# A change to a kernel

A Trainium2 kernel in raw Bass. Each change is traced through the code before it is run; then its result is given, and at the end why.

## The inputs

From the reference program:

~~~python
kernel_name = 'mk_adaln_attn_ffn_d1_seqx_r8_7fd052'
~~~

The reference program's inputs, by name, type and shape:

~~~text
x: float32 [8, 128, 256]
itok_B_0_6: int32 [8]
itok_Bx257_0_4111: int32 [8, 257]
itok_B_37_3939: int32 [8]
L0_cond_W: float32 [256, 256]
L0_cond_A: float32 [8, 16, 256]
L0_cond_Bm: float32 [8, 256, 16]
L0_cond_scalings: float32 [8]
L0_attn_W_in: float32 [8224, 256]
L0_attn_W_out: float32 [256, 2048]
L0_attn_gamma: float32 [2048]
L0_attn_beta: float32 [2048]
L0_attn_D: float32 [32, 64]
L0_cond2_Wq: float32 [256, 256]
L0_cond2_Wk: float32 [128, 256]
L0_cond2_Wv: float32 [128, 256]
L0_cond2_Wo: float32 [256, 256]
L0_cond2_q_norm_scale: float32 [32]
L0_cond2_k_norm_scale: float32 [32]
L0_cond2_k_blocks: float32 [4112, 4, 16, 32]
L0_cond2_v_blocks: float32 [4112, 4, 16, 32]
L0_ffn_w1: float32 [1024, 256]
L0_ffn_w2: float32 [256, 1024]
~~~

## The kernel

This version passes the check below. Parts that the changes do not touch are left out, as marked.

~~~python
from contextlib import ExitStack
import concourse.bass as bass
from concourse import mybir
F32 = mybir.dt.float32
F32R = mybir.dt.float32r
BF16 = mybir.dt.bfloat16
I32 = mybir.dt.int32
ALU = mybir.AluOpType
ACT = mybir.ActivationFunctionType
AX = mybir.AxisListType
P = 128
B, T, DM = 8, 128, 256
TOK = B * T
HALF = TOK // 2
KD = DM // P
H, HP = 32, 64
DI = H * HP
NG = 8
GH = H // NG
GW = GH * HP
FT = DI // P
RANK_ALL = 128
AH, AG, HD = 8, 4, 32
QK = (AH + AG) * HD
KV = 2 * AG * HD
NBLK, BLK = 257, 16
# ... lines 27 to 32 stand in the diff
MAGIC = 12582912.0
NEG = -1.0e30
SM_SCALE = 1.0 / 16.0
TWO_PI = 6.283185307179586
TURN = (6.28125, 0.0019350051879882812, 3.019916050561733e-07)
PI_SAFE = 3.1415925
SKIP = 4096.0
C_ID, C_EYE, C_JM, C_INV, C_P, C_AD, C_TAB, C_GRP, C_N = 0, 128, 1152, 1408, 1424, 1425, 1426, 1434, 1438
# ... lines 41 to 43 left out
    def next(self):
        self.k += 1
        return self.now()
# ... lines 47 to 53 left out
def build(nc, d, out):
    ctx = ExitStack()
    with ctx:
        def sb(name, shape, dt=F32, where=ctx):
            return where.enter_context(nc.sbuf_tensor(name, shape, dt))
# ... lines 59 to 67 left out
        inv_freq = con[:, C_INV:C_INV + 16]
# ... lines 69 to 72 left out
        y_all = sb("y_all", [P, B, DI])
        woutT = sb("woutT", [P, FT, DM])
        gam = sb("gam", [P, 2, FT])
        ones = sb("ones", [P, P])
# ... lines 77 to 79 left out
        pos = sb("pos", [P, 2, B])
# ... lines 81 to 84 left out
        offf = sb("offf", [P, 2, B])
        slotf = sb("slotf", [P, 2, B])
        taddr = sb("taddr", [P, 2, B], I32)
        blk = sb("blk", [P, 2, B], I32)
        blkf = sb("blkf", [P, 2, B])
        key = sb("key", [P, 2, B])
        keyi = sb("keyi", [P, 2, B], I32)
        win = sb("win", [P, 2, B])
# ... lines 93 to 98 stand in the diff
        s_wa, s_alog, s_dec, s_dec0, s_decd = sem("s_wa"), sem("s_alog"), sem("s_dec"), sem("s_dec0"), sem("s_decd")
        s_wbc_in, s_wxz_in = sem("s_wbc_in"), sem("s_wxz_in")
# ... lines 101 to 103 left out
        s_dec_in, s_scan = sem("s_dec_in"), sem("s_scan")
        s_cb, s_g, s_y, s_y_free, s_gate = sem("s_cb"), sem("s_g"), sem("s_y"), sem("s_y_free"), sem("s_gate")
        s_dve, s_xd = sem("s_dve"), sem("s_xd")
        s_taddr, s_blk, s_key, s_keyd, s_keyrow = sem("s_taddr"), sem("s_blk"), sem("s_key"), sem("s_keyd"), sem("s_keyrow")
        s_old, s_win, s_newd = sem("s_old"), sem("s_win"), [sem("s_newd0"), sem("s_newd1")]
        s_kv = [sem(f"s_kv{b}") for b in range(B)]
        s_xtok = [sem("s_xtok0"), sem("s_xtok1")]
        s_w1in, s_w2in, s_wqkv, s_wo_in, s_nrow = sem("s_w1in"), sem("s_w2in"), sem("s_wqkv"), sem("s_wo_in"), sem("s_nrow")
        s_ones, s_betaw, s_betac, s_gamma = sem("s_ones"), sem("s_betaw"), sem("s_betac"), sem("s_gamma")
        s_wss, s_wsum, s_wms, s_wsqrt, s_wq = sem("s_wss"), sem("s_wsum"), sem("s_wms"), sem("s_wsqrt"), sem("s_wq")
        s_qall = sem("s_qall")
        s_ang, s_sin = sem("s_ang"), sem("s_sin")
        s_var, s_std, s_rstd, s_yn = sem("s_var"), sem("s_std"), sem("s_rstd"), sem("s_yn")
        s_tr, s_tr_act, s_tr_dve = sem("s_tr"), sem("s_tr_act"), sem("s_tr_dve")
        s_wout, s_x1, s_x1t, s_x1e = sem("s_wout"), sem("s_x1"), sem("s_x1t"), sem("s_x1e")
        s_qkv, s_sq, s_v, s_msq, s_rms, s_qn, s_rot, s_qk = (sem("s_qkv"), sem("s_sq"), sem("s_v"), sem("s_msq"), sem("s_rms"),
                                                            sem("s_qn"), sem("s_rot"), sem("s_qk"))
# ... lines 121 to 126 left out
        bank = ctx.enter_context(nc.psum_tensor("bank", [P, 8, 512], F32))
        phase1 = ExitStack()
# ... lines 129 to 144 stand in the diff
        th = sb1("th", [P, 2, GW])
        sz = sb1("sz", [P, 2, GW])
        xd = sb1("xd", [P, 2, GW])
        ysum = sb1("ysum", [P, 2, GW])
        zero = sb1("zero", [P, KD])
        d_row = sb1("d_row", [P, DI])
        y_flat = y_all[:].rearrange("p b f -> p (b f)")
        xT = y_flat[:, 0:2048].rearrange("p (k n) -> p k n", k=KD)
        xam = y_flat[:, 2048:3072]
        wcT = y_flat[:, 3072:3584].rearrange("p (k n) -> p k n", k=KD)
        aT = y_flat[:, 3584:3840].rearrange("p (k n) -> p k n", k=KD)
        bT = y_flat[:, 3840:4096]
        wa = y_flat[:, 4096:4352].rearrange("p (k n) -> p k n", k=KD)
        ea = y_flat[0:H, 4352:5376].rearrange("p (b t) -> p b t", b=B)
        decT = y_flat[0:H, 5376:6400].rearrange("p (b t) -> p b t", b=B)
        adi = sb1("adi", [P, B], I32)
        adf = sb1("adf", [P, B])
        scal = sb1("scal", [P, 1])
        amask = sb1("amask", [P, B])
        wa_hi = sb1("wa_hi", [P, KD, P], F32R)
        wa_lo = sb1("wa_lo", [P, KD, P], F32R)
# ... lines 166 to 177 stand in the diff
        wqkv = sb("wqkv", [P, KD, 512])
        woT = sb("woT", [P, KD, DM])
        nrow = sb("nrow", [P, 2, HD])
        rbuf = sb("rbuf", [P, 4 * 2 * QK])
        ang = rbuf[:, 0:128].rearrange("p (b i) -> p b i", b=B)
        kk, ks, r1, r2, r3, rc = (rbuf[:, 128 + 256 * q:384 + 256 * q].rearrange("p (a b i) -> p a b i", a=2, b=B)
                                  for q in range(6))
        trig = sb("trig", [P, 2, B, 16])
        rot = sb("rot", [P, 2, B, 2, 2, 16])
        sq, qn, tsin, tcos = (rbuf[:, 2 * QK * q:2 * QK * (q + 1)].rearrange("p (s n) -> p s n", s=2) for q in range(4))
# ... lines 188 to 193 left out
        kv_old = sb("kv_old", [P, B, KV])
# ... lines 195 to 214 left out
        w2q = sb("w2q", [P, FFT, DM], BF16)
        wss = sb("wss", [P, 2])
        wms = sb("wms", [P, 2])
        wsq = sb("wsq", [P, 2])
# ... lines 219 to 223 left out
        xqT = y_flat[:, 2048:2304].bitcast(BF16).rearrange("p (s k n) -> p s k n", s=2, k=KD)
        gq = fbuf[:, 0:1024].bitcast(BF16).rearrange("p (s n) -> p s n", s=2)
        gqT = fbuf[:, 1024:2048].bitcast(BF16).rearrange("p (s n) -> p s n", s=2)
        o_out = y_flat[:, 2304:2816].rearrange("p (s n) -> p s n", s=2)
        ao_sb = y_flat[:, 2816:3328].rearrange("p (s n) -> p s n", s=2)
        hid = y_flat[:, 8192:10240].rearrange("p (s n) -> p s n", s=2)
        gr = y_flat[:, 10240:11264]
# ... lines 231 to 237 stand in the diff
            eng.wait_ge(s_gate, NG * B + 2)
            eng.wait_ge(s_xz_act, NG * B * 2)
            eng.wait_ge(s_wxz, NG)
        @block.sync
        def _(sp):
# ... lines 243 to 254 left out
            sp.dma_start(woutT[:], d["woutT"]).then_inc(s_mid, 16)
            sp.dma_start(gam[:], d["gam"]).then_inc(s_mid, 16)
# ... lines 257 to 259 left out
            sp.dma_start(dec_b[:], dec_d[0:GH].rearrange("h b t -> h (b t)").partition_broadcast(P)).then_inc(s_dec_in, 16)
            with sp.Fori(1, NG) as g:
                sp.wait_ge(s_wbc, g)
                sp.dma_start(wbc[:], d["wbc"][bass.ds(g, 1)].rearrange("o p k n -> (o p) k n")).then_inc(s_wbc_in, 16)
                sp.wait_ge(s_wxz, g)
                sp.dma_start(wxz[:], d["wxz"][bass.ds(g, 1)].rearrange("o p k n -> (o p) k n")).then_inc(s_wxz_in, 16)
                sp.wait_ge(s_scan, g * GH)
                sp.dma_start(dec_b[:], dec_d[bass.ds(g * GH, GH)].rearrange("h b t -> h (b t)").partition_broadcast(P)).then_inc(s_dec_in, 16)
# ... lines 268 to 277 stand in the diff
                sp.dma_start(key_d.rearrange("b t -> t b"), key[:, 1, :]).then_inc(s_keyd, 16)
            sp.wait_ge(s_keyd, 16)
            sp.dma_start(keyrow[:], key_d.rearrange("b t -> (b t)").partition_broadcast(P)).then_inc(s_keyrow, 16)
            sp.dma_start(woT[:], d["woT"]).then_inc(s_wo_in, 16)
            for n in range(B):
# ... lines 283 to 287 left out
                sp.dma_start(new_d[n * T:(n + 1) * T, :], kvrow[:, n % 2, :]).then_inc(s_newd[n % 2], 16)
# ... lines 289 to 294 left out
        def _(pool):
            nc.gpsimd.memset(zero[:], 0.0).then_inc(s_zero, 1)
            pool.wait_ge(s_zero, 1)
            with pool.Fori(0, NG) as g:
                pool.wait_ge(s_wbc_in, g * 16 + 16)
                pool.wait_ge(s_proj, g * 16 + 8)
                nc.gpsimd.tensor_tensor(wbc_hi[:], wbc[:], zero[:].unsqueeze(2).broadcast_to([P, KD, 512]), ALU.add).then_inc(s_hi, 1)
                pool.wait_ge(s_hi, g * 2 + 1)
                nc.gpsimd.tensor_tensor(wbc_lo[:], wbc[:], wbc_hi[:].bitcast(F32), ALU.subtract).then_inc(s_wbc, 1)
                pool.wait_ge(s_wxz_in, g * 16 + 16)
                pool.wait_ge(s_proj, g * 16 + 16)
# ... lines 306 to 329 stand in the diff
                    pool.wait_ge(s_qk, 2 * n - 2)
                for t, dst in enumerate((tsin, tcos)):
                    for a, (lo, heads) in enumerate(((0, AH), (AH * HD, AG))):
                        nc.gpsimd.tensor_tensor(
                            dst[:, s, lo:lo + heads * HD].rearrange("p (h e) -> p h e", e=HD),
                            qn[:, s, lo:lo + heads * HD].rearrange("p (h e) -> p h e", e=HD),
                            rot[:, t, n, a, :, :].rearrange("p u i -> p (u i)").unsqueeze(1).broadcast_to([P, heads, HD]),
                            ALU.mult).then_inc(s_rot, 1)
            pool.wait_ge(s_win, 1)
            pool.wait_ge(s_newd[0], 16 * B // 2)
# ... lines 340 to 345 stand in the diff
                                                 bounds_check=TOK - 1, oob_is_err=False).then_inc(s_kv[b], 16)
            for b in range(3):
                written(b)
            for n in range(B):
# ... lines 350 to 352 left out
                nc.gpsimd.tensor_tensor(qz[:, n % 2, :, :], kqT[:, n % 2, 2 * P:4 * P].unsqueeze(1).broadcast_to([P, AG, 2 * P]),
                                        group_rows.unsqueeze(2).broadcast_to([P, AG, 2 * P]), ALU.mult).then_inc(s_qz, 1)
# ... lines 355 to 357 left out
        def _(act):
            for u in range(4):
                m, half = u % 2, u // 2
                act.wait_ge(s_h0, u + 1)
                nc.scalar.copy(h0hi[:, m, half * HALF:(half + 1) * HALF], bank[:, 2 + u, :]).then_inc(s_h0hi, 1)
# ... lines 363 to 370 left out
            act.wait_ge(s_betaw, 1)
            nc.scalar.copy(betaw[:], bank[0:1, 4, 0:DM]).then_inc(s_betac, 1)
            with act.Fori(0, NG) as g:
# ... lines 374 to 377 left out
                for b in range(B):
                    act.wait_ge(s_y, g * B + b + 1)
                    act.wait_ge(s_xz_free, g * B + b + 7)
# ... lines 381 to 396 stand in the diff
                if n >= 2:
                    act.wait_ge(s_tr, 4 * n - 4)
                act.wait_ge(s_rstd, n + 1)
                nc.scalar.activation(nwt[:, n % 2, :], y_all[:, n, :], ACT.Identity, bias=nmr[:, n % 2:n % 2 + 1],
                                     scale=rstd[:, n % 2:n % 2 + 1]).then_inc(s_yn, 1)
            def squares(n):
# ... lines 403 to 406 left out
                    act.wait_ge(s_newd[s], 16 * (n // 2))
                nc.scalar.activation(sq[:, s, :], bank[:, 7, 0:QK], ACT.Square).then_inc(s_sq, 1)
# ... lines 409 to 418 stand in the diff
                        if n >= 2:
                            act.wait_ge(s_wout, n - 1)
                        nc.scalar.copy(tr[:, n % 2, q * 512:(q + 1) * 512], bank[:, q, :]).then_inc(s_tr_act, 1)
                if n >= 2:
# ... lines 423 to 431 stand in the diff
                act.wait_ge(s_nb, n + 1)
                if n >= 2:
                    act.wait_ge(s_o, 2 * n - 2)
                for h in range(AH):
                    sl = slice(h * NKEY, (h + 1) * NKEY)
                    nc.scalar.activation(nwt[:, s, sl], nwt[:, s, sl], ACT.Exp, bias=nb[:, s, h:h + 1], scale=SM_SCALE,
                                         accum_out=esum[:, s, h:h + 1]).then_inc(s_exp, 1)
# ... lines 439 to 443 left out
            act.wait_ge(s_yn, B)
# ... lines 445 to 447 left out
            for n in range(B + 3):
# ... lines 449 to 455 left out
                if 0 <= n - 1 < B:
# ... lines 457 to 459 left out
                    nc.scalar.copy(oT[:, 1 - s, :, :].rearrange("p k n -> p (k n)"), bank[:, 0, 0:DM]).then_inc(s_ote, 1)
# ... lines 461 to 482 left out
        def _(dve):
# ... lines 484 to 504 left out
            for u in range(4):
# ... lines 506 to 508 left out
                nc.vector.tensor_tensor(h0lo[:, m, sl], bank[:, 2 + u, :], h0hi[:, m, sl].bitcast(F32),
                                        ALU.subtract).then_inc(s_h0lo, 1)
# ... lines 511 to 515 left out
            nc.vector.tensor_scalar(pos[:, 0, :], kvf[:], pcol, -float(WIN), ALU.add, ALU.add).then_inc(s_dve, 1)
            step.next()
            nc.vector.tensor_scalar(pos[:, 1, :], kvf[:], pcol, None, ALU.add).then_inc(s_dve, 1)
            step.next()
            nc.vector.tensor_scalar(thr[:], kvf[:], -1.0, float(WIN), ALU.mult, ALU.add).then_inc(s_dve, 1)
# ... lines 521 to 523 left out
            nc.vector.tensor_scalar(posc[:], pos[:], 0.0, None, ALU.max).then_inc(s_dve, 1)
# ... lines 525 to 529 left out
            nc.vector.tensor_scalar(offi[:], posi[:], BLK - 1, None, ALU.bitwise_and).then_inc(s_dve, 1)
            dve.wait_ge(s_dve, step.next())
            nc.vector.tensor_copy(slotf[:], slot[:]).then_inc(s_dve, 1)
            step.next()
            nc.vector.tensor_copy(offf[:], offi[:]).then_inc(s_dve, 1)
# ... lines 535 to 541 stand in the diff
                    nc.vector.tensor_tensor_scan(decay[:, h, :], dec_b[:, h, :], eye, 0.0, ALU.mult, ALU.add).then_inc(s_scan, 1)
                def finish(b):
# ... lines 544 to 546 left out
                    nc.vector.tensor_tensor(ysum[:, s, :], bank[:, 6 + s, 0:GW], xd[:, s, :], ALU.add).then_inc(s_y_free, 1)
                    dve.wait_ge(s_xz_free, g * B + b + 9)
                    dve.wait_ge(s_y_free, g * B + b + 3)
                    nc.vector.scalar_tensor_tensor(
                        y_all[:, b, bass.ds(g * GW, GW)], ysum[:, s, :], 0.5, sz[:, s, :],
                        ALU.mult, ALU.mult).then_inc(s_gate, 1)
                for b in range(B):
                    s = b % 2
                    dve.wait_ge(s_y, g * B + b + 1)
                    if b == 0:
                        dve.wait_ge(s_scan, g * GH + GH)
                    dve.wait_ge(s_cb, g * B + b + 1)
                    nc.vector.tensor_tensor(
                        gT[:, s, :, :].rearrange("s (i e) t -> s e i t", e=2),
                        bank[:, 2 + 2 * s:4 + 2 * s, 0:256].rearrange("s e (i t) -> s e i t", t=T),
                        decay[:, :, b * T:(b + 1) * T].rearrange("s (i e) t -> s e i t", e=2),
                        ALU.mult).then_inc(s_g, 1)
                    dve.wait_ge(s_gate, g * B + b + 1)
                    dve.wait_ge(s_xz_act, g * 16 + b * 2 + 2)
                    nc.vector.tensor_tensor(xd[:, s, :], bank[:, b % 2, 0:GW], d_row[:, bass.ds(g * GW, GW)],
                                            ALU.mult).then_inc(s_xd, 1)
                    nc.vector.scalar_tensor_tensor(sz[:, s, :], th[:, s, :], 1.0, bank[:, b % 2, GW:2 * GW],
# ... lines 569 to 640 stand in the diff
                    dve.wait_ge(s_rms, n - 1)
                dve.wait_ge(s_sq, n + 1)
                nc.vector.tensor_reduce(ss[:, s, :], sq[:, s, :].rearrange("p (h e) -> p h e", e=HD), AX.X,
                                        ALU.add).then_inc(s_dve, 1)
                dve.wait_ge(s_dve, step.next())
                nc.vector.tensor_scalar(msq[:, s, :], ss[:, s, :], 1.0 / HD, RMS_EPS, ALU.mult, ALU.add).then_inc(s_msq, 1)
                dve.wait_ge(s_rms, n + 1)
                nc.vector.reciprocal(rinv[:, s, :], rms[:, s, :]).then_inc(s_dve, 1)
# ... lines 649 to 652 left out
                nc.vector.tensor_tensor(qn[:, s, :].rearrange("p (h e) -> p h e", e=HD),
                                        bank[:, 7, 0:QK].rearrange("p (h e) -> p h e", e=HD),
                                        rinv[:, s, :].unsqueeze(2).broadcast_to([P, AH + AG, HD]), ALU.mult).then_inc(s_qn, 1)
            def rotate(n):
# ... lines 657 to 664 left out
                for u, op in ((0, ALU.subtract), (1, ALU.add)):
# ... lines 666 to 668 left out
            def winner(hf, b):
                nc.vector.scalar_tensor_tensor(hit[:], keyrow[:], key[:, hf, b:b + 1], order[:], ALU.is_equal,
                                               ALU.mult).then_inc(s_dve, 1)
# ... lines 672 to 679 stand in the diff
                nc.vector.tensor_scalar(wr, wr, MAGIC, 1.0, ALU.subtract, ALU.min).then_inc(s_wq, 1)
                dve.wait_ge(s_wq, 3 * a + 2)
                nc.vector.tensor_scalar(q[:].rearrange("p k n -> p (k n)"), wr, -1.0, None, ALU.max).then_inc(s_wq, 1)
                dve.wait_ge(s_wq, 3 * a + 3)
            for n in range(B + 1):
# ... lines 685 to 690 left out
                if n:
                    dve.wait_ge(s_wout, n)
                    dve.wait_ge(s_xtok[(n - 1) % 2], 16 * ((n - 1) // 2 + 1))
                    nc.vector.tensor_tensor(x1[:, n - 1, :], bank[:, 4 + (n - 1) % 2, 0:DM], x_tok[:, (n - 1) % 2, :],
                                            ALU.add).then_inc(s_x1, 1)
# ... lines 696 to 704 stand in the diff
                    nc.vector.tensor_tensor(wn2[:], wn[:], wms[:], ALU.mult).then_inc(s_dve, 1)
                    dve.wait_ge(s_dve, step.next())
                    nc.vector.tensor_tensor(wn[:], wn2[:], wsq[:], ALU.add).then_inc(s_dve, 1)
                    dve.wait_ge(s_dve, step.next())
                    nc.vector.tensor_scalar(irms[:], wn[:], 0.5, None, ALU.mult).then_inc(s_dve, 1)
                    dve.wait_ge(s_dve, step.next())
# ... lines 711 to 730 stand in the diff
                s = n % 2
                if n >= 2:
                    dve.wait_ge(s_max, 8 * n - 8)
                nc.vector.tensor_scalar(maskb[:, s, :], jm, thr[:, n:n + 1], NEG, ALU.is_lt, ALU.mult).then_inc(s_dve, 1)
# ... lines 735 to 738 left out
                for h in range(AH):
                    dve.wait_ge(s_sc, 4 * n + h // 2 + 1)
                    nc.vector.tensor_tensor_reduce(
                        out=nwt[:, s, h * NKEY:(h + 1) * NKEY], in0=bank[:, 1 + h // 2, (h % 2) * NKEY:(h % 2 + 1) * NKEY],
                        in1=maskb[:, s, :], scale=1.0, scalar=NEG, op0=ALU.add, op1=ALU.max,
                        accum_out=mx[:, s, h:h + 1]).then_inc(s_max, 1)
# ... lines 745 to 747 left out
                nc.vector.tensor_scalar(nb[:, s, :], mx[:, s, :], -SM_SCALE, None, ALU.mult).then_inc(s_nb, 1)
            def quantised(src, dst, rounded, which, n, done):
                nc.vector.tensor_reduce(amax[:, which, n:n + 1], src, AX.X, ALU.max, apply_absolute_value=True).then_inc(s_dve, 1)
                dve.wait_ge(s_dve, step.next())
                nc.vector.tensor_scalar(amax[:, which, n:n + 1], amax[:, which, n:n + 1], Q_EPS, 1.0 / 127.0, ALU.max,
                                        ALU.mult).then_inc(s_dve, 1)
                dve.wait_ge(s_dve, step.next())
                nc.vector.reciprocal(qscale[:, which, n:n + 1], amax[:, which, n:n + 1]).then_inc(s_dve, 1)
                step.next()
                nc.vector.tensor_tensor(back[:, which, n:n + 1], amax[:, which, n:n + 1], irms[:, which:which + 1],
                                        ALU.mult).then_inc(s_dve, 1)
                dve.wait_ge(s_dve, step.next())
                nc.vector.tensor_scalar(rounded, src, qscale[:, which, n:n + 1], MAGIC, ALU.mult, ALU.add).then_inc(done, 1)
                dve.wait_ge(done, 2 * n + 1)
                nc.vector.tensor_scalar(dst, rounded, MAGIC, None, ALU.subtract).then_inc(done, 1)
            dve.wait_ge(s_yn, B)
            dve.wait_ge(s_x1, B)
            masked(0)
            for n in range(B + 3):
                s = n % 2
                if 0 <= n - 1 < B:
# ... lines 769 to 772 left out
                    nc.vector.reciprocal(ersum[:, t, :], esum[:, t, :]).then_inc(s_dve, 1)
# ... lines 774 to 780 left out
                    for c in range(2):
                        nc.vector.tensor_tensor(o_heads[:, c], pv_heads[:, c, c], sums[:, c].unsqueeze(3).broadcast_to([P, 2, 2, HD]),
# ... lines 783 to 788 stand in the diff
                        dve.wait_ge(s_xq, 2 * n - 4)
                    quantised(ao_sb[:, 1 - s, :], xq[:, n - 1, :], xr[:, 1 - s, :], 0, n - 1, s_xq)
# ... lines 791 to 803 left out
                if 0 <= n - 3 < B:
# ... lines 805 to 808 left out
                    nc.vector.scalar_tensor_tensor(o_out[:, t, :], bank[:, 0, 0:DM], back[:, 1, m:m + 1], x1[:, m, :],
                                                   ALU.mult, ALU.add).then_inc(s_fin, 1)
        @block.tensor
        def _(pe):
# ... lines 813 to 844 left out
            with pe.Fori(0, NG) as g:
# ... lines 846 to 867 left out
                for b in range(B):
# ... lines 869 to 875 left out
                    for k in range(KD):
                        nc.tensor.matmul(bank[:, b % 2, :], h0hi[:, k, ts], wxz_hi[:, k, :], start=k == 0, stop=False)
                        nc.tensor.matmul(bank[:, b % 2, :], h0hi[:, k, ts], wxz_lo[:, k, :], start=False, stop=False)
                        last = nc.tensor.matmul(bank[:, b % 2, :], h0lo[:, k, ts], wxz_hi[:, k, :], start=False, stop=k == KD - 1)
# ... lines 880 to 883 left out
                    for i in range(2):
                        for e in range(2):
                            rows = slice(e * HP, (e + 1) * HP)
                            last = nc.tensor.matmul(bank[:, 2 + 2 * s + e, i * T:(i + 1) * T],
                                                    bcT[rows, i, ts], bcT[rows, 2 + i, ts], start=True, stop=True)
                    last.then_inc(s_cb, 1)
# ... lines 890 to 896 stand in the diff
                    if n:
                        pe.wait_ge(s_tr_act, 2 * n) if q < 2 else pe.wait_ge(s_tr_dve, 2 * n)
                    for c in range(4 * q, 4 * q + 4):
                        last = nc.tensor.transpose(bank[:, q, (c % 4) * P:(c % 4 + 1) * P], nwt[:, n % 2, c * P:(c + 1) * P], ident)
                    last.then_inc(s_tr, 1)
            def project(n):
                s = n % 2
                pe.wait_ge(s_tr_act, 2 * n + 2)
# ... lines 905 to 911 stand in the diff
                nc.tensor.matmul(bank[:, 4 + s, 0:DM], ones[0:1, :], betaw[:], start=False, stop=True).then_inc(s_wout, 1)
            def qkv(n):
                pe.wait_ge(s_x1e, n + 1)
                if n:
                    pe.wait_ge(s_qn, n)
# ... lines 917 to 932 stand in the diff
                        pe.wait_ge(s_x1e, n - 1)
# ... lines 934 to 936 left out
                if n + 1 < B:
# ... lines 938 to 943 stand in the diff
                    pe.wait_ge(s_qn, B)
# ... lines 945 to 951 left out
                for c, src in enumerate((kv_old[:, n, 0:P], kv_new[:, n, 0:P], q_all[:, n, 0:P], q_all[:, n, P:2 * P])):
# ... lines 953 to 1048 left out
def _layout(i):
# ... lines 1050 to 1066 left out
    w_in = i["L0_attn_W_in"]
# ... lines 1068 to 1106 left out
~~~

## The check

Each version is built for the chip and then run in the instruction-level simulator with its race detector on. The run must end, and the outputs must be finite and agree with the reference within bounds. A version can fail by a data race, a semaphore race, a deadlock, NaN or inf, wrong values, a read of memory that it has not written, or a refusal by the build. The simulator fills memory that was never written with NaN and refuses most reads of bytes that still belong to an earlier tile. The race detector takes semaphore waits and drains, with what follows from them, as order. Queue order serves between TensorE's matmuls and transposes, except in the row-tile case below; on another engine it does not order a compute instruction's write after an earlier compute instruction's read, whatever the distance. It also counts as data races, when nothing orders them, two engines on one PSUM bank and 32-partition quadrant, reads included; two matmuls from different row tiles of one tiling mode into one bank and quadrant; and two Pool instructions in which different Q7 cores both read or both write the same 16 partitions, the cores being counted from each operand's start partition. A wait on an engine's compute instruction covers its earlier compute instructions. Most reads of SBUF or PSUM bytes last written under another tensor's name are refused, padding included.

## Change 1, to the kernel above

~~~diff
--- before.py
+++ after.py
@@ -27,6 +27,7 @@
 CACHE_ROWS = 16 * NBLK * BLK
 WIN = 128
 NKEY = 2 * WIN
+EARLY = 5
 FF = 1024
 FFT = FF // P
 LN_EPS, RMS_EPS, Q_EPS = 1e-5, 1e-6, 1e-5
@@ -93,6 +94,12 @@
         wz = sb("wz", [P, 2, B])
         wini = sb("wini", [P, 2, B], I32)
         thr = sb("thr", [P, B])
+        st = sb("st", [P, 2, 4, 6])
+        mv = sb("mv", [P, 2, 2])
+        var = sb("var", [P, 2])
+        std = sb("std", [P, 2])
+        rstd = sb("rstd", [P, 2])
+        nmr = sb("nmr", [P, 2])
         s_front, s_front2, s_con, s_mid, s_late = sem("s_front"), sem("s_front2"), sem("s_con"), sem("s_mid"), sem("s_late")
         s_xa, s_xam = sem("s_xa"), sem("s_xam")
         s_h0, s_h0hi, s_h0lo = sem("s_h0"), sem("s_h0hi"), sem("s_h0lo")
@@ -129,16 +136,16 @@
         ctx.enter_context(phase1)
         def sb1(name, shape, dt=F32):
             return sb(name, shape, dt, phase1)
-        h0hi = sb1("h0hi", [P, KD, TOK], F32R)
-        h0lo = sb1("h0lo", [P, KD, TOK], F32R)
+        dec_b = sb1("dec_b", [P, GH, B * T])
         wbc = sb1("wbc", [P, KD, 512])
         wxz = sb1("wxz", [P, KD, 512])
         wbc_hi = sb1("wbc_hi", [P, KD, 512], F32R)
         wbc_lo = sb1("wbc_lo", [P, KD, 512], F32R)
+        h0hi = sb1("h0hi", [P, KD, TOK], F32R)
+        h0lo = sb1("h0lo", [P, KD, TOK], F32R)
         wxz_hi = sb1("wxz_hi", [P, KD, 512], F32R)
         wxz_lo = sb1("wxz_lo", [P, KD, 512], F32R)
         bcT = sb1("bcT", [P, 4, TOK])
-        dec_b = sb1("dec_b", [P, GH, B * T])
         decay = sb1("decay", [P, GH, B * T])
         gT = sb1("gT", [P, 2, GH, T])
         x_sb = sb1("x_sb", [P, 2, GW])
@@ -166,12 +173,6 @@
         phase1.close()
         nwt = sb("nwt", [P, 2, DI])
         tr = sb("tr", [P, 2, DI])
-        st = sb("st", [P, 2, 4, 6])
-        mv = sb("mv", [P, 2, 2])
-        var = sb("var", [P, 2])
-        std = sb("std", [P, 2])
-        rstd = sb("rstd", [P, 2])
-        nmr = sb("nmr", [P, 2])
         x_tok = sb("x_tok", [P, 2, DM])
         x1 = sb("x1", [P, B, DM])
         x1T = sb("x1T", [P, 2, KD, P])
@@ -231,7 +232,7 @@
         qz = y_flat[:, 11264:13312].rearrange("p (s g n) -> p s g n", s=2, g=AG)
         w1 = kv_new[:].rearrange("p b n -> p (b n)")
         w2 = kv_old[:].rearrange("p b n -> p (b n)")
-        wr = rbuf[:, 1024:3072]
+        wr = y_flat[:, 0:2048]
         block = ctx.enter_context(nc.Block())
         def mixer_over(eng):
             eng.wait_ge(s_y, NG * B + 2)
@@ -268,10 +269,10 @@
             mixer_over(sp)
             for n in range(2):
                 sp.dma_start(x_tok[:, n, :], d["x"][n]).then_inc(s_xtok[n], 16)
+            sp.dma_start(wqkv[:], d["wqkv"]).then_inc(s_wqkv, 16)
             sp.dma_start(w1, d["w1"]).then_inc(s_w1in, 16)
             sp.dma_start(w2, d["w2"]).then_inc(s_w2in, 16)
             sp.dma_start(nrow[:].rearrange("p a n -> p (a n)"), d["nrow"].partition_broadcast(P)).then_inc(s_nrow, 16)
-            sp.dma_start(wqkv[:], d["wqkv"]).then_inc(s_wqkv, 16)
             sp.dma_start(order[:], d["order"].partition_broadcast(P)).then_inc(s_keyrow, 16)
             sp.wait_ge(s_key, 1)
             with nc.allow_non_contiguous_dma(reason="1024 words, once"):
@@ -306,24 +307,25 @@
                 nc.gpsimd.tensor_tensor(wxz_hi[:], wxz[:], zero[:].unsqueeze(2).broadcast_to([P, KD, 512]), ALU.add).then_inc(s_hi, 1)
                 pool.wait_ge(s_hi, g * 2 + 2)
                 nc.gpsimd.tensor_tensor(wxz_lo[:], wxz[:], wxz_hi[:].bitcast(F32), ALU.subtract).then_inc(s_wxz, 1)
+            pool.wait_ge(s_betaw, 1)
+            nc.gpsimd.tensor_tensor(woutT[:], woutT[:], gam[:, 0, :].unsqueeze(2).broadcast_to([P, FT, DM]),
+                                    ALU.mult).then_inc(s_gamma, 1)
             pool.wait_ge(s_taddr, 1)
             for hf in range(2):
                 for b in range(B):
                     nc.gpsimd.indirect_dma_start(blk[:, hf, b:b + 1], None, d["tables"],
                                                  bass.IndirectOffsetOnAxis(ap=taddr[:, hf, b:b + 1], axis=0),
                                                  bounds_check=B * NBLK - 1, oob_is_err=False).then_inc(s_blk, 16)
-            pool.wait_ge(s_betaw, 1)
-            nc.gpsimd.tensor_tensor(woutT[:], woutT[:], gam[:, 0, :].unsqueeze(2).broadcast_to([P, FT, DM]),
-                                    ALU.mult).then_inc(s_gamma, 1)
             mixer_over(pool)
-            pool.wait_ge(s_key, 1)
-            pool.wait_ge(s_wq, 6)
-            for b in range(B):
-                nc.gpsimd.indirect_dma_start(kv_old[:, b, :], None, d["cache"],
-                                             bass.IndirectOffsetOnAxis(ap=keyi[:, 0, b:b + 1], axis=0),
-                                             bounds_check=CACHE_ROWS - 1, oob_is_err=False).then_inc(s_old, 16)
             for n in range(B):
                 s = n % 2
+                if n == 2:
+                    pool.wait_ge(s_key, 1)
+                    pool.wait_ge(s_wq, 6)
+                    for b in range(B):
+                        nc.gpsimd.indirect_dma_start(kv_old[:, b, :], None, d["cache"],
+                                                     bass.IndirectOffsetOnAxis(ap=keyi[:, 0, b:b + 1], axis=0),
+                                                     bounds_check=CACHE_ROWS - 1, oob_is_err=False).then_inc(s_old, 16)
                 pool.wait_ge(s_qn, n + 1)
                 pool.wait_ge(s_sin, 1)
                 if n >= 2:
@@ -340,6 +342,10 @@
             pool.wait_ge(s_newd[1], 16 * B // 2)
             pool.wait_ge(s_old, 16 * B)
             def written(b):
+                if b == EARLY:
+                    pool.wait_ge(s_win, 2)
+                if b == B - 1:
+                    pool.wait_ge(s_win, 3)
                 for hf, dst in enumerate((kv_old, kv_new)):
                     nc.gpsimd.indirect_dma_start(dst[:, b, :], None, new_d,
                                                  bass.IndirectOffsetOnAxis(ap=wini[:, hf, b:b + 1], axis=0),
@@ -381,16 +387,6 @@
                     act.wait_ge(s_proj, g * 16 + b + 25)
                     nc.scalar.copy(x_sb[:, b % 2, :], bank[:, b % 2, 0:GW]).then_inc(s_xz_act, 1)
                     nc.scalar.activation(th[:, b % 2, :], bank[:, b % 2, GW:2 * GW], ACT.Tanh, scale=0.5).then_inc(s_xz_act, 1)
-            mixer_over(act)
-            act.wait_ge(s_ang, 1)
-            nc.scalar.activation(trig[:].rearrange("p a b i -> p (a b i)"), rc.rearrange("p a b i -> p (a b i)"),
-                                 ACT.Sin).then_inc(s_sin, 1)
-            act.wait_ge(s_sin, 1)
-            for a, (w, w_in) in enumerate(((w1, s_w1in), (w2, s_w2in))):
-                act.wait_ge(w_in, 16)
-                if a:
-                    act.wait_ge(s_wss, 1)
-                nc.scalar.activation(wr, w, ACT.Square, accum_out=wss[:, a:a + 1]).then_inc(s_wss, 1)
             def normed(n):
                 act.wait_ge(s_var, n + 1)
                 nc.scalar.activation(std[:, n % 2:n % 2 + 1], var[:, n % 2:n % 2 + 1], ACT.Sqrt).then_inc(s_std, 1)
@@ -409,10 +405,18 @@
                 nc.scalar.copy(kvrow[:, s, P:2 * P], bank[:, 7, QK:512]).then_inc(s_v, 1)
                 act.wait_ge(s_msq, n + 1)
                 nc.scalar.activation(rms[:, s, :], msq[:, s, :], ACT.Sqrt).then_inc(s_rms, 1)
+            def weights_squared():
+                for a, (w, w_in) in enumerate(((w1, s_w1in), (w2, s_w2in))):
+                    act.wait_ge(w_in, 16)
+                    if a:
+                        act.wait_ge(s_wss, 1)
+                    nc.scalar.activation(wr, w, ACT.Square, accum_out=wss[:, a:a + 1]).then_inc(s_wss, 1)
+            act.wait_ge(s_scan, NG * GH)
             normed(0)
-            act.wait_ge(s_wms, 1)
-            nc.scalar.activation(wsq[:], wms[:], ACT.Sqrt).then_inc(s_wsqrt, 1)
             for n in range(B + 1):
+                if n == 2:
+                    act.wait_ge(s_wms, 1)
+                    nc.scalar.activation(wsq[:], wms[:], ACT.Sqrt).then_inc(s_wsqrt, 1)
                 if n < B:
                     for q in range(2):
                         act.wait_ge(s_tr, 4 * n + q + 1)
@@ -423,9 +427,16 @@
                     squares(n - 2)
                 if n + 1 < B:
                     normed(n + 1)
+                if n == 0:
+                    act.wait_ge(s_ang, 1)
+                    nc.scalar.activation(trig[:].rearrange("p a b i -> p (a b i)"), rc.rearrange("p a b i -> p (a b i)"),
+                                         ACT.Sin).then_inc(s_sin, 1)
                 if n:
                     act.wait_ge(s_x1t, n)
                     nc.scalar.copy(x1T[:, (n - 1) % 2, :, :].rearrange("p k n -> p (k n)"), bank[:, 6, 0:DM]).then_inc(s_x1e, 1)
+                if n == 1:
+                    act.wait_ge(s_sin, 1)
+                    weights_squared()
             squares(B - 1)
             def exps(n):
                 s = n % 2
@@ -535,7 +546,27 @@
             dve.wait_ge(s_dve, step.next())
             nc.vector.tensor_tensor(taddr[:], slotf[:], table_of.unsqueeze(1).broadcast_to([P, 2, B]),
                                     ALU.add).then_inc(s_taddr, 1)
-            with dve.Fori(0, NG) as g:
+            def stats(n):
+                s = n % 2
+                if n >= 2:
+                    dve.wait_ge(s_std, n - 1)
+                for c in range(4):
+                    nc.vector.bn_stats(st[:, s, c, :], y_all[:, n, c * 512:(c + 1) * 512]).then_inc(s_dve, 1)
+                    v = step.next()
+                dve.wait_ge(s_dve, v)
+                nc.vector.bn_aggr(mv[:, s, :], st[:, s, :, :].rearrange("p c n -> p (c n)")).then_inc(s_dve, 1)
+                dve.wait_ge(s_dve, step.next())
+                nc.vector.tensor_scalar(var[:, s:s + 1], mv[:, s, 1:2], LN_EPS, None, ALU.add).then_inc(s_var, 1)
+            def invert(n):
+                s = n % 2
+                if n >= 2:
+                    dve.wait_ge(s_yn, n - 1)
+                dve.wait_ge(s_std, n + 1)
+                nc.vector.reciprocal(rstd[:, s:s + 1], std[:, s:s + 1]).then_inc(s_dve, 1)
+                dve.wait_ge(s_dve, step.next())
+                nc.vector.scalar_tensor_tensor(nmr[:, s:s + 1], mv[:, s, 0:1], -1.0, rstd[:, s:s + 1],
+                                               ALU.mult, ALU.mult).then_inc(s_rstd, 1)
+            def group(g, beside=lambda b: None):
                 dve.wait_ge(s_dec_in, g * 16 + 16)
                 dve.wait_ge(s_g, g * B + 2)
                 for h in range(GH):
@@ -569,72 +600,63 @@
                                                    ALU.add, ALU.mult).then_inc(s_xz_free, 1)
                     if b:
                         finish(b - 1)
+                    beside(b)
                 finish(B - 1)
+            with dve.Fori(0, NG - 1) as g:
+                group(g)
+            def early(b):
+                if b in (2, 4):
+                    dve.wait_ge(s_gate, (NG - 1) * B + b // 2 + 2)
+                    stats(b // 2 - 1)
+                if b == 6:
+                    dve.wait_ge(s_blk, 16 * 2 * B)
+                    nc.vector.tensor_copy(blkf[:], blk[:]).then_inc(s_dve, 1)
+                    dve.wait_ge(s_dve, step.next())
+                    nc.vector.scalar_tensor_tensor(key[:], blkf[:], float(BLK), offf[:], ALU.mult, ALU.add).then_inc(s_dve, 1)
+                    dve.wait_ge(s_dve, step.next())
+                    nc.vector.tensor_copy(keyi[:], key[:]).then_inc(s_key, 1)
+                if b == B - 1:
+                    invert(0)
+            group(NG - 1, early)
             mixer_over(dve)
-            dve.wait_ge(s_blk, 16 * 2 * B)
-            nc.vector.tensor_copy(blkf[:], blk[:]).then_inc(s_dve, 1)
-            dve.wait_ge(s_dve, step.next())
-            nc.vector.scalar_tensor_tensor(key[:], blkf[:], float(BLK), offf[:], ALU.mult, ALU.add).then_inc(s_dve, 1)
-            dve.wait_ge(s_dve, step.next())
-            nc.vector.tensor_copy(keyi[:], key[:]).then_inc(s_key, 1)
-            def stats(n):
-                s = n % 2
-                if n >= 2:
-                    dve.wait_ge(s_std, n - 1)
-                for c in range(4):
-                    nc.vector.bn_stats(st[:, s, c, :], y_all[:, n, c * 512:(c + 1) * 512]).then_inc(s_dve, 1)
+            def angles():
+                nc.vector.tensor_tensor(ang, pos[:, 1, :].unsqueeze(2).broadcast_to([P, B, 16]),
+                                        inv_freq.unsqueeze(1).broadcast_to([P, B, 16]), ALU.mult).then_inc(s_dve, 1)
+                dve.wait_ge(s_dve, step.next())
+                for a in range(2):
+                    nc.vector.tensor_scalar(r1[:, a], ang, 1.0 / TWO_PI, 0.25 * a, ALU.mult, ALU.add).then_inc(s_dve, 1)
                     v = step.next()
                 dve.wait_ge(s_dve, v)
-                nc.vector.bn_aggr(mv[:, s, :], st[:, s, :, :].rearrange("p c n -> p (c n)")).then_inc(s_dve, 1)
-                dve.wait_ge(s_dve, step.next())
-                nc.vector.tensor_scalar(var[:, s:s + 1], mv[:, s, 1:2], LN_EPS, None, ALU.add).then_inc(s_var, 1)
-            def invert(n):
-                s = n % 2
-                if n >= 2:
-                    dve.wait_ge(s_yn, n - 1)
-                dve.wait_ge(s_std, n + 1)
-                nc.vector.reciprocal(rstd[:, s:s + 1], std[:, s:s + 1]).then_inc(s_dve, 1)
-                dve.wait_ge(s_dve, step.next())
-                nc.vector.scalar_tensor_tensor(nmr[:, s:s + 1], mv[:, s, 0:1], -1.0, rstd[:, s:s + 1],
-                                               ALU.mult, ALU.mult).then_inc(s_rstd, 1)
-            stats(0)
-            nc.vector.tensor_tensor(ang, pos[:, 1, :].unsqueeze(2).broadcast_to([P, B, 16]),
-                                    inv_freq.unsqueeze(1).broadcast_to([P, B, 16]), ALU.mult).then_inc(s_dve, 1)
-            dve.wait_ge(s_dve, step.next())
-            for a in range(2):
-                nc.vector.tensor_scalar(r1[:, a], ang, 1.0 / TWO_PI, 0.25 * a, ALU.mult, ALU.add).then_inc(s_dve, 1)
-                v = step.next()
-            dve.wait_ge(s_dve, v)
-            nc.vector.tensor_scalar(ks, r1, MAGIC, None, ALU.add).then_inc(s_dve, 1)
-            dve.wait_ge(s_dve, step.next())
-            nc.vector.tensor_scalar(kk, ks, MAGIC, None, ALU.subtract).then_inc(s_dve, 1)
-            dve.wait_ge(s_dve, step.next())
-            for a in range(2):
-                nc.vector.scalar_tensor_tensor(r2[:, a], kk[:, a], -TURN[0], ang, ALU.mult, ALU.add).then_inc(s_dve, 1)
-                v = step.next()
-            dve.wait_ge(s_dve, v)
-            nc.vector.scalar_tensor_tensor(r3, kk, -TURN[1], r2, ALU.mult, ALU.add).then_inc(s_dve, 1)
-            dve.wait_ge(s_dve, step.next())
-            nc.vector.scalar_tensor_tensor(r1, kk, -TURN[2], r3, ALU.mult, ALU.add).then_inc(s_dve, 1)
-            dve.wait_ge(s_dve, step.next())
-            for a in range(2):
-                nc.vector.tensor_scalar(r2[:, a], r1[:, a], TWO_PI / 4 * a, None, ALU.add).then_inc(s_dve, 1)
-                v = step.next()
-            dve.wait_ge(s_dve, v)
-            nc.vector.tensor_scalar(rc, r2, PI_SAFE, -PI_SAFE, ALU.min, ALU.max).then_inc(s_ang, 1)
-            invert(0)
-            dve.wait_ge(s_nrow, 16)
-            nc.vector.tensor_scalar(nrow[:], nrow[:], 1.0, None, ALU.add).then_inc(s_dve, 1)
-            dve.wait_ge(s_sin, 1)
-            dve.wait_ge(s_dve, step.next())
-            for t in range(2):
+                nc.vector.tensor_scalar(ks, r1, MAGIC, None, ALU.add).then_inc(s_dve, 1)
+                dve.wait_ge(s_dve, step.next())
+                nc.vector.tensor_scalar(kk, ks, MAGIC, None, ALU.subtract).then_inc(s_dve, 1)
+                dve.wait_ge(s_dve, step.next())
                 for a in range(2):
-                    for u in range(2):
-                        nc.vector.tensor_tensor(rot[:, t, :, a, u, :], trig[:, t, :, :],
-                                                nrow[:, a, u * 16:(u + 1) * 16].unsqueeze(1).broadcast_to([P, B, 16]),
-                                                ALU.mult).then_inc(s_dve, 1)
-                        v = step.next()
-            dve.wait_ge(s_dve, v)
+                    nc.vector.scalar_tensor_tensor(r2[:, a], kk[:, a], -TURN[0], ang, ALU.mult, ALU.add).then_inc(s_dve, 1)
+                    v = step.next()
+                dve.wait_ge(s_dve, v)
+                nc.vector.scalar_tensor_tensor(r3, kk, -TURN[1], r2, ALU.mult, ALU.add).then_inc(s_dve, 1)
+                dve.wait_ge(s_dve, step.next())
+                nc.vector.scalar_tensor_tensor(r1, kk, -TURN[2], r3, ALU.mult, ALU.add).then_inc(s_dve, 1)
+                dve.wait_ge(s_dve, step.next())
+                for a in range(2):
+                    nc.vector.tensor_scalar(r2[:, a], r1[:, a], TWO_PI / 4 * a, None, ALU.add).then_inc(s_dve, 1)
+                    v = step.next()
+                dve.wait_ge(s_dve, v)
+                nc.vector.tensor_scalar(rc, r2, PI_SAFE, -PI_SAFE, ALU.min, ALU.max).then_inc(s_ang, 1)
+            def rotations():
+                dve.wait_ge(s_nrow, 16)
+                nc.vector.tensor_scalar(nrow[:], nrow[:], 1.0, None, ALU.add).then_inc(s_dve, 1)
+                dve.wait_ge(s_sin, 1)
+                dve.wait_ge(s_dve, step.next())
+                for t in range(2):
+                    for a in range(2):
+                        for u in range(2):
+                            nc.vector.tensor_tensor(rot[:, t, :, a, u, :], trig[:, t, :, :],
+                                                    nrow[:, a, u * 16:(u + 1) * 16].unsqueeze(1).broadcast_to([P, B, 16]),
+                                                    ALU.mult).then_inc(s_dve, 1)
+                            v = step.next()
+                dve.wait_ge(s_dve, v)
             def qk_norm(n):
                 s = n % 2
                 if n >= 2:
@@ -672,8 +694,11 @@
                 dve.wait_ge(s_dve, step.next())
                 nc.vector.reduce_max(win[:, hf, b:b + 1], hit[:], AX.X).then_inc(s_dve, 1)
                 dve.wait_ge(s_dve, step.next())
-            dve.wait_ge(s_wsum, 1)
-            nc.vector.tensor_scalar(wms[:], bank[:, 5, 0:2], 1.0 / (FF * DM), Q_EPS, ALU.mult, ALU.max).then_inc(s_wms, 1)
+            def winners(b0, b1):
+                nc.vector.tensor_scalar(wz[:, :, b0:b1], win[:, :, b0:b1], 0.0, SKIP, ALU.is_equal, ALU.mult).then_inc(s_dve, 1)
+                dve.wait_ge(s_dve, step.next())
+                nc.vector.scalar_tensor_tensor(wini[:, :, b0:b1], win[:, :, b0:b1], -1.0, wz[:, :, b0:b1],
+                                               ALU.add, ALU.add).then_inc(s_win, 1)
             def round_weights(a, w, q):
                 nc.vector.tensor_scalar(wr, w, wrms[:, a:a + 1], MAGIC, ALU.mult, ALU.add).then_inc(s_wq, 1)
                 dve.wait_ge(s_wq, 3 * a + 1)
@@ -696,9 +721,16 @@
                 if n >= 2:
                     qk_norm(n - 2)
                 if n + 1 < B:
-                    stats(n + 1)
+                    if n:
+                        stats(n + 1)
                     invert(n + 1)
                 if n == 0:
+                    angles()
+                if n == 1:
+                    rotations()
+                    dve.wait_ge(s_wsum, 1)
+                    nc.vector.tensor_scalar(wms[:], bank[:, 4, 0:2], 1.0 / (FF * DM), Q_EPS, ALU.mult, ALU.max).then_inc(s_wms, 1)
+                if n == 2:
                     dve.wait_ge(s_wsqrt, 1)
                     nc.vector.reciprocal(wn[:], wsq[:]).then_inc(s_dve, 1)
                     dve.wait_ge(s_dve, step.next())
@@ -711,20 +743,22 @@
                     nc.vector.reciprocal(wrms[:], irms[:]).then_inc(s_dve, 1)
                     dve.wait_ge(s_dve, step.next())
                     round_weights(0, w1, w1q)
+                if n == 3:
+                    round_weights(1, w2, w2q)
+                if 2 <= n < 2 + EARLY:
                     dve.wait_ge(s_keyrow, 32)
-                if n == 1:
-                    round_weights(1, w2, w2q)
-                if n < B:
-                    winner(0, n)
-                    winner(1, n)
-                if n == B - 1:
-                    nc.vector.tensor_scalar(wz[:], win[:], 0.0, SKIP, ALU.is_equal, ALU.mult).then_inc(s_dve, 1)
-                    dve.wait_ge(s_dve, step.next())
-                    nc.vector.scalar_tensor_tensor(wini[:], win[:], -1.0, wz[:], ALU.add, ALU.add).then_inc(s_win, 1)
+                    winner(0, n - 2)
+                    winner(1, n - 2)
+                if n == 1 + EARLY:
+                    winners(0, EARLY)
                 if n >= 2:
                     rotate(n - 2)
             qk_norm(B - 1)
             rotate(B - 1)
+            for b in range(EARLY, B - 1):
+                winner(0, b)
+                winner(1, b)
+            winners(EARLY, B - 1)
             dve.wait_ge(s_dve, step.now())
             nc.vector.tensor_copy(identb[:], ident).then_inc(s_qall, 1)
             def masked(n):
@@ -783,6 +817,10 @@
                                                 ALU.mult).then_inc(s_o, 1)
                 if n + 1 < B:
                     masked(n + 1)
+                if n == 0:
+                    winner(0, B - 1)
+                    winner(1, B - 1)
+                    winners(B - 1, B)
                 if 0 <= n - 1 < B:
                     dve.wait_ge(s_aoe, n)
                     if n >= 3:
@@ -890,7 +928,6 @@
                     if b:
                         mix(b - 1)
                 mix(B - 1)
-            mixer_over(pe)
             def transposed(n):
                 pe.wait_ge(s_yn, n + 1)
                 for q in range(4):
@@ -905,7 +942,7 @@
                 pe.wait_ge(s_tr_dve, 2 * n + 2)
                 if n >= 2:
                     pe.wait_ge(s_x1, n - 1)
-                if n == 1:
+                if n == 2:
                     pe.wait_ge(s_wms, 1)
                 for c in range(FT):
                     nc.tensor.matmul(bank[:, 4 + s, 0:DM], tr[:, s, c * P:(c + 1) * P], woutT[:, c, :], start=c == 0, stop=False)
@@ -917,16 +954,15 @@
                 for k in range(KD):
                     last = nc.tensor.matmul(bank[:, 7, :], x1T[:, n % 2, k, :], wqkv[:, k, :], start=k == 0, stop=k == KD - 1)
                 last.then_inc(s_qkv, 1)
+            transposed(0)
             pe.wait_ge(s_gamma, 1)
             pe.wait_ge(s_betac, 1)
-            transposed(0)
-            pe.wait_ge(s_wss, 2)
-            pe.wait_ge(s_ones, 1)
-            nc.tensor.matmul(bank[:, 5, 0:2], ones[:], wss[:], start=True, stop=True).then_inc(s_wsum, 1)
-            pe.wait_ge(s_wqkv, 16)
+            mixer_over(pe)
             for n in range(B + 1):
                 if n < B:
                     project(n)
+                if n == 1:
+                    pe.wait_ge(s_wqkv, 16)
                 if n:
                     pe.wait_ge(s_x1, n)
                     if n >= 2:
@@ -938,6 +974,9 @@
                     transposed(n + 1)
                 if n:
                     qkv(n - 1)
+                if n == 1:
+                    pe.wait_ge(s_wss, 2)
+                    nc.tensor.matmul(bank[:, 4, 0:2], ones[:], wss[:], start=True, stop=True).then_inc(s_wsum, 1)
             def keys(n):
                 pe.wait_ge(s_kv[n], 32)
                 if n == 0:
~~~

### Trace

1. Hunks in order.
 - EARLY = 5 added.
 - `st mv var std rstd nmr` become persistent.
 - Phase-1 order: `dec_b` first, then `wbc wxz wbc_hi wbc_lo`, then `h0hi h0lo`.
 - `wr` moves from `rbuf` to `y_flat[:, 0:2048]`, which is `y_all[:, 0]`.
 - SP: the `wqkv` load goes earlier.
 - Pool: gamma product before the `blk` gathers; `kv_old` gathers at n == 2; `written` waits s_win 2 and 3.
 - ACT: `mixer_over` dropped, s_scan wait added, Sin at n == 0, squares at n == 1, weight Sqrt at n == 2.
 - DVE: last group peeled with `early`; angles, rotations, weights and winners spread over the loop.
 - PE: `transposed(0)` before `mixer_over`; the weight sum goes to bank 4; the s_ones wait is gone.

2. Overlay after `phase1.close()`. `dec_b` is 4*1024*4 = 16 KiB, `nwt` 2*2048*4 = 16 KiB: same bytes. `tr` (16 KiB) covers `wbc wxz wbc_hi wbc_lo` (4 KiB each). `x_tok` starts in `h0hi`. Only `nwt` and part of `tr` are written before a `mixer_over`.

3. May ACT write `nwt` in `normed(0)`? It waits `s_scan, NG * GH` = 32, all scans, and each scan group waited for its `dec_b` DMA. No scan or DMA on those 16 KiB remains. Slot 1 is inside the same range.

4. May ACT write `tr[:, 0, 0:1024]`, the bytes of `wbc`? It waits s_tr 1, from `transposed(0)`, which PE issues after group 7. PE's group-7 matmuls use the split weights made from `wbc`, so Pool's reads precede them. Slot 1 lies on `wbc_hi`/`wbc_lo`, read by PE before s_tr. DVE's `tr` writes follow its own `mixer_over`, which names s_wxz 8. Closed.

5. Semaphore bases: `mixer_over` waits s_gate 66, so the base is 2. At b = 2, `early` waits 56 + 3 = 59, unit 57 = (7,0): `y_all[:, 0]` is complete for `stats(0)`. At b = 4 it waits 60: `y_all[:, 1]`. Each `step.next()` in these matches one s_dve increment, and both run outside the Fori, so the Python counter agrees.

6. Does the peeled group deadlock? At b = 6 DVE waits s_blk 256. Pool in g = 7 waits s_proj at most 128; ACT's `g * 16 + b + 25` shows group 7 beginning at 128, so Pool needs group 6 only. Then s_betaw (ACT needs it before its own loop) and s_taddr, incremented before the DVE loop. The gathers proceed. At b = 7 `invert(0)` waits s_std 1. ACT's b = 7 needs s_xz_free 70; the finish wait `+9` gives base 8, so unit 5 suffices, already issued by DVE. Its s_y 64 is unit 5's. ACT leaves its loop, meets s_var 1, and issues Sqrt. DVE proceeds. No cycle.

7. PSUM before `mixer_over(pe)`: `transposed(0)` writes banks 0 to 3. It waits s_yn 1, which follows s_rstd 1, which DVE issues after b = 7's `gT`, `xd` and `sz`. DVE reads of banks 0 to 5 are thus covered, and ACT's reads of banks 0 and 1 precede `s_yn` on ACT. The remaining `finish(7)` reads bank 6+1 = 7. `project(0)` on bank 4 comes after `mixer_over(pe)`. No shared bank.

8. `wr` on `y_all[:, 0]`: readers are `stats(0)` (s_var) and ACT's Identity of `normed(0)`. A write after ACT's own earlier read needs a wait or an explicit drain here: Identity increments s_yn, PE waits it and increments s_tr, ACT waits s_tr 1 before `weights_squared`. The second square waits s_wss 1. DVE first writes `wr` at n = 2 after s_wsqrt, behind s_wms, s_wsum and s_wss 2. Printed later views begin at 2048.

9. `rbuf`: `ang` to `rc` span 0 to 1664; `sq` is 0:768, `qn` 768:1536, `tsin` from 1536. `squares(0)` runs at ACT n = 2 after s_ang; `qn` is written at DVE n = 2 after `rotations` waited s_sin; Pool waits s_sin before `tsin`. All reads of the angle scratch precede.

10. Trips n = 0 and 1. ACT n = 0: tr copies, `normed(1)` (s_var 2 already given by `early`), s_ang. DVE n = 0: copies, `invert(1)`, `angles`: matches. `stats(2)` at n = 1 waits s_std 1 and rewrites `mv` slot 0; the earlier `nmr` read is covered because DVE passed s_tr, which rests on s_rstd. PE n = 1: project(1), x1 transpose, `transposed(2)` (s_yn 3 from DVE `stats(2)`/`invert(2)`, issued before DVE's s_wsum wait), `qkv(0)` after s_x1e 1, then s_wss 2. ACT n = 1 gives x1e, then the squares. Closed.

11. Bank 4 for the sum: project(0)'s value is read by DVE `x1(0)`; PE waited `s_x1, 1` at n = 1. `project(2)` waits s_wms 1, so it cannot write before DVE reads the two columns. Only project(1) lies between, complete in bank 5.

12. The removed s_ones wait: is `ones` written before PE's sum? The memset is in a left-out line. Pool's printed code holds none, so it is likely DVE's, before its group loop. PE waits on a later instruction of DVE (s_rstd through s_yn), which covers it. The `project` row read has the same cover.

13. n = 2 and 3: ACT waits s_wms at n = 2, given at DVE n = 1. DVE waits s_wsqrt after qk_norm(0), stats(3), invert(3), all of which ACT serves in order. Pool at n = 2 waits s_wq 6, reached at DVE n = 3 before `rotate(1)`; Pool has served n = 0 and 1, so DVE gets there. `kv_old` gathers overwrite `w2` after its last read.

14. Winners: n = 2..6 treat b = 0..4, s_win 1 at n = 6; b = 5, 6 after the loop, s_win 2; b = 7 at final n = 0, s_win 3. `written(5)` waits 2, `written(7)` waits 3. DVE reaches b = 7 after masked(1), which needs only kv for b = 0 and 1, written under s_win 1. The columns of `wini` are disjoint. `hit` and `keyrow` allocations are left out; at n = 0 no printed quantised stage has begun on DVE.

15. The persistent statistics add under 0.5 KiB to phase 1 and nothing to the later total. Phase 1 prints about 112 KiB beside roughly 89 KiB persistent, under 208 KiB. The SP reorder is harmless: PE waits s_wqkv at n = 1 before `qkv(0)`.

16. Riskiest is the early `nwt`/`tr` write over phase-1 bytes, held by `act.wait_ge(s_scan, NG * GH)` and the exact 16 KiB match, with bank safety from s_rstd. Every followed suspicion closes; residual doubt lies in left-out allocations. The forecast is a pass.

Verdict before the run: it passes the check (chance of passing: 82 in 100).

### Result

The version passed the check.

## Why change 1 passed

A near version failed with a data race:

~~~text
RaceCondition: Single-core race (core 0)
WRITE(rbuf) without proper synchronization with prior op READ(rbuf) which is Pool instruction #66, but this WRITE is only synchronized with Pool instructions through #46.
Prior Instruction I-256 :  PL TensorTensor out=[dt.float32@rbuf_set+2560:[[3072, 128], [1, 128]]] in=[dt.float32@rbuf_set+1024:[[3072, 128], [1, 128]], dt.float32@rot_set+544:[[1024, 128], [0, 4], [1, 32]]] op=AluOpType.mult  update:S[s_rot]++1
[cut]
~~~

From that version to this one:

~~~diff
--- before.py
+++ after.py
@@ -233,5 +233,5 @@
         w1 = kv_new[:].rearrange("p b n -> p (b n)")
         w2 = kv_old[:].rearrange("p b n -> p (b n)")
-        wr = rbuf[:, 1024:3072]
+        wr = y_flat[:, 0:2048]
         block = ctx.enter_context(nc.Block())
         def mixer_over(eng):
~~~

The place most likely to break is the scratch `wr` once its users come later and Pool's `s_wq` wait no longer precedes every product. In the near version it is `rbuf[:, 1024:3072]`, while `sq, qn, tsin, tcos` are 768-word pieces of `rbuf`. It therefore covers `qn` from word 1024 and all of `tsin` and `tcos`.

The reported Pool product writes word 2560 and reads `qn` at 1024 and `rot` at 544. That is n = 0, t = 1, a = 1. The message does not name the writer. It is likely the first pass of `round_weights(0, w1, w1q)` at DVE n = 2, issued after `qk_norm(0)` has released Pool and before `rotate(0)`.

Before the change, Pool waited `s_wq, 6` ahead of every product, so both roundings were over. The change puts that wait under `if n == 2:`, leaving the products of n = 0 and 1 free to run beside the rounding.

`wr = y_flat[:, 0:2048]` takes the scratch out of `rbuf`. Those bytes are `y_all[:, 0]`. Their last readers are `stats(0)`, which leads to s_var, and the Identity of `normed(0)`, which leads to s_yn, then PE's transposes, then the ACT wait on s_tr before `weights_squared()`. The later printed `y_flat` views start at 2048.

The deciding rule, that a write needs a semaphore path from another engine's earlier read, comes from the message and the check.

The trace in hindsight. Step 8 decided it: it traces the readers of `y_all[:, 0]` and finds the s_yn and s_tr path before the first square. Step 9 checks only the angle scratch in `rbuf`. No step says what the old place of `wr` would have hit, and step 16 ranks the `nwt`/`tr` overlay as riskiest instead. Recounted and right: the bases 2 and 8, the waits 59, 60 and 70, the 1664-word span and the 112 KiB. Step 12 guessed where `ones` is written, step 10 leaned on a DVE s_tr wait that is not printed, and step 14 left the places of `hit` and `keyrow` open. The pass settles these for the check, not for a chip.

To carry over. When a wait is moved into a loop and the work it fenced is spread over trips, list every view of the shared scratch in elements and check each reader in the trips that now run before the wait. If the scratch moves instead, trace the last readers of its new bytes.
